# A change to a kernel

A Trainium2 kernel in Tile. Each change is traced through the code before it is run; then its result is given, and at the end why.

## The inputs

From the reference program:

~~~python
kernel_name = 'mk_sandwich_d1_jaxref_r8_993c89'
~~~

The reference program's inputs, by name, type and shape:

~~~text
L0_attn_hidden_states: float32 [32, 256, 128]
L0_attn_encoder_hidden_states: float32 [1, 256, 128]
L0_attn_scorer_logits: float32 [1, 256]
L0_attn_ln1_g: float32 [128]
L0_attn_ln1_b: float32 [128]
L0_attn_c_attn_w: float32 [128, 384]
L0_attn_c_attn_b: float32 [384]
L0_attn_attn_proj_w: float32 [128, 128]
L0_attn_attn_proj_b: float32 [128]
L0_attn_lnx_g: float32 [128]
L0_attn_lnx_b: float32 [128]
L0_attn_q_attn_w: float32 [128, 128]
L0_attn_q_attn_b: float32 [128]
L0_attn_x_kv_w: float32 [128, 256]
L0_attn_x_kv_b: float32 [256]
L0_attn_x_proj_w: float32 [128, 128]
L0_attn_x_proj_b: float32 [128]
L0_attn_ln2_g: float32 [128]
L0_attn_ln2_b: float32 [128]
L0_attn_fc_w: float32 [128, 512]
L0_attn_fc_b: float32 [512]
L0_attn_mlp_proj_w: float32 [512, 128]
L0_attn_mlp_proj_b: float32 [128]
L0_ffn_gate_w: float32 [128, 8]
L0_ffn_gate_b: float32 [8]
L0_ffn_sw1: float32 [1, 128, 256]
L0_ffn_sb1: float32 [1, 256]
L0_ffn_sw2: float32 [1, 128, 128]
L0_ffn_sb2: float32 [1, 128]
L0_ffn_rw1: float32 [8, 128, 256]
L0_ffn_rb1: float32 [8, 256]
L0_ffn_rw2: float32 [8, 128, 128]
L0_ffn_rb2: float32 [8, 128]
~~~

## The kernel

This version passes the check below. Parts that the changes do not touch are left out, as marked.

~~~python
from contextlib import ExitStack
import concourse.bass as bass
import concourse.tile as tile
from concourse import mybir
from concourse._compat import with_exitstack
from concourse.masks import make_identity
F32 = mybir.dt.float32
BF16 = mybir.dt.bfloat16
AF = mybir.ActivationFunctionType
ALU = mybir.AluOpType
AX = mybir.AxisListType
PSUM = bass.MemoryType.PSUM
P = 128
D = 128
S = 256
NH = 16
HD = 8
NG = 4
NJ = 4
FF = 512
NE = 8
EPS = 1e-5
SCALE = HD ** -0.5
NEG = -1e30
LAG = 13
V_BUFS = 4
QK_BUFS = 4
AHEAD = 8
SOON = 2
COLS = ["ln1_g", "ln1_b", "lnx_g", "lnx_b", "ln2_g", "ln2_b", "bq", "bk", "bqx", "bkx", "bv", "bvx"]
C_FC = len(COLS)
C_B1 = C_FC + FF // P
NCOL = C_B1 + 2 * (NE + 1)
R_BO, R_BOX, R_BM, R_SC = 0, D, 2 * D, 3 * D
R_GB = R_SC + S
NROW = R_GB + NE
@with_exitstack
def transformer_moe_kernel(ctx: ExitStack, tc: tile.TileContext, ins, out: bass.AP):
    nc = tc.nc
    x_in = ins["x"]
    NT = x_in.shape[0] // P
    NB = NT // 2
    const = ctx.enter_context(tc.tile_pool(name="const", bufs=1))
    h_all = const.tile([P, NT, D], F32, name="h_all")
    xv = x_in.rearrange("(n p) d -> p n d", p=P)
    cols = const.tile([P, NCOL], F32, name="cols")
    nc.scalar.dma_start(out=cols, in_=ins["cols"])
    rows = const.tile([P, NROW], F32, name="rows")
    def weight(name, shape, src, eng):
        t = const.tile(shape, F32, name=name)
        eng.dma_start(out=t, in_=src)
        return t
# ... lines 53 to 58 left out
    wqx = weight("wqx", [P, D], ins["q_attn_w"], nc.scalar)
    def col(i):
        return cols[:, i : i + 1]
    c_of = {n: col(i) for i, n in enumerate(COLS)}
    def row(at, n):
        return rows[:, at : at + n]
    ident = const.tile([P, P], F32, name="ident")
    make_identity(nc, ident)
    ident_b = const.tile([P, P], BF16, name="ident_b")
    make_identity(nc, ident_b)
    nhalf = const.tile([P, 4], F32, name="nhalf")
    nc.gpsimd.memset(nhalf, -0.5)
    strips = const.tile([P, 9 * P + 2 * 32], BF16, name="strips")
    eyes = strips[:, 0 : 9 * P].rearrange("p (a n) -> p a n", n=P)
    eye = eyes[:, 0:4, :]
    eye_q = {False: eye, True: eyes[:, 4:9, :]}
    tri_q, tri_k = strips[:, 9 * P : 9 * P + 32], strips[:, 9 * P + 32 : 9 * P + 64]
    q_spare = {cross: const.tile([HD, S], BF16, name=f"q_spare{int(cross)}") for cross in (False, True)}
    k_spare = const.tile([HD, 3, S], BF16, name="k_spare")
    parts = const.tile([1, 3, S], BF16, name="parts")
    mod32 = const.tile([P, 3 * NJ], F32, name="mod32")
    div32 = const.tile([P, 4], F32, name="div32")
    pick = const.tile([P, NJ, P], BF16, name="pick")
    def spares():
        for cross, t in q_spare.items():
            nc.gpsimd.memset(t, 0.0)
            nc.gpsimd.affine_select(out=t, in_=t, compare_op=ALU.is_ge, fill=NEG, base=2 * cross,
                                    pattern=[[1, S]], channel_multiplier=-32)
        nc.gpsimd.memset(q_spare[True][0:1], 1.0)
        nc.gpsimd.memset(k_spare, 0.0)
        first = k_spare[:, 0, :]
# ... lines 90 to 94 left out
    def diagonals():
        nc.gpsimd.memset(strips[0:32], 0.0)
        for t, n, base in ((eye, 4, 0), (eye_q[True], 5, -2)):
            nc.gpsimd.affine_select(out=t[0:32], in_=t[0:32], compare_op=ALU.not_equal, fill=1.0, base=base,
                                    pattern=[[32, n], [-1, P]], channel_multiplier=1)
        for t, m in ((tri_q, 1), (tri_k, -1)):
            nc.gpsimd.affine_select(out=t[0:32], in_=t[0:32], compare_op=ALU.is_ge, fill=NEG, base=0,
                                    pattern=[[-m, 32]], channel_multiplier=m)
        for g in range(1, NG):
            nc.sync.dma_start(out=strips[32 * g : 32 * g + 32], in_=strips[0:32])
    def logit_parts():
        left = const.tile([1, S], F32, name="left")
        nc.vector.tensor_scalar(left, rows[0:1, R_SC : R_SC + S], -3e38, None, ALU.max)
        for i in range(3):
            nc.vector.tensor_copy(parts[:, i, :], left)
            if i < 2:
                nc.vector.tensor_tensor(left, left, parts[:, i, :], ALU.subtract)
    def picks():
        nc.vector.tensor_reduce(
            mod32, ident.rearrange("p (t r) -> p r t", r=32)[:, 0 : 3 * NJ, :], AX.X, ALU.add)
        nc.vector.tensor_reduce(div32, ident.rearrange("p (t r) -> p t r", r=32), AX.X, ALU.add)
        pick_j = const.tile([P, NJ], F32, name="pick_j")
        nc.vector.tensor_reduce(pick_j, mod32.rearrange("p (t j) -> p j t", j=NJ), AX.X, ALU.add)
        nc.vector.tensor_copy(pick, pick_j.unsqueeze(2).to_broadcast([P, NJ, P]))
    bqs = const.tile([P, 2], F32, name="bqs")
# ... lines 120 to 122 left out
    def bank(name, dtype=F32, n=512):
        return rings["ps"].tile([P, n], dtype, tag="ps", name=name)
    out_bias = {cross: const.tile([P, 1, D], F32, name=f"out_bias{int(cross)}") for cross in (False, True)}
    def out_biases():
        for cross, name, w, at in ((False, "bv", wo, R_BO), (True, "bvx", wox, R_BOX)):
            wide = const.tile([P, P], F32, name=f"{name}_wide")
            nc.vector.tensor_copy(wide, c_of[name].to_broadcast([P, P]))
            pb = bank("pb")
            nc.tensor.matmul(pb[:, 0:D], lhsT=wide, rhs=w, start=True, stop=True)
            nc.vector.tensor_tensor(out_bias[cross][:, 0, :], pb[:, 0:D], row(at, D), ALU.add)
    def moments(pool, srcs, tag):
        n = len(srcs)
        st = pool.tile([P, n, 6], F32, tag=f"st{tag}", name="st")
        mv = pool.tile([P, n, 2], F32, tag=f"mv{tag}", name="mv")
        for i, s in enumerate(srcs):
            nc.vector.bn_stats(st[:, i, :], s)
            nc.vector.bn_aggr(mv[:, i, :], st[:, i, :])
        return mv
    def rsqrt(pool, mv, mul, add, tag):
        n = mv.shape[1]
        r = pool.tile([P, n], F32, tag=f"r{tag}", name="r")
        nc.gpsimd.tensor_scalar(r, mv[:, :, 1], mul, add, ALU.mult, ALU.add)
        nc.gpsimd.tensor_tensor(r, r, nhalf[:, 0:n], ALU.pow)
        return r
    def normed(dst, src, mv, r, i):
        nc.vector.tensor_scalar(dst, src, mv[:, i, 0:1], r[:, i : i + 1], ALU.subtract, ALU.mult)
    with ExitStack() as actx:
        rings["sc"] = actx.enter_context(tc.tile_pool(name="ps_sc", bufs=2, space=PSUM))
        rings["ps"] = actx.enter_context(tc.tile_pool(name="ps_a", bufs=4, space=PSUM))
        wk = actx.enter_context(tc.tile_pool(name="wk", bufs=3))
        wl = actx.enter_context(tc.tile_pool(name="wl", bufs=5))
        wtp = actx.enter_context(tc.tile_pool(name="wtp", bufs=1))
        kx = actx.enter_context(tc.tile_pool(name="kx", bufs=1))
        dram = actx.enter_context(tc.tile_pool(name="dram", bufs=1, space=bass.MemoryType.DRAM))
        def transposed(srcs, g, b, dst):
            pt = bank("pt_x")
            for i, s in enumerate(srcs):
                nc.tensor.transpose(pt[:, i * P : (i + 1) * P], s, ident)
            n = len(srcs) * P
            if g is None:
                nc.scalar.copy(dst, pt[:, 0:n])
            else:
                nc.scalar.activation(dst, pt[:, 0:n], AF.Identity, bias=b, scale=g)
        def query_rows(name):
            return dram.tile([NJ, 32, 4, S], BF16, name=name)
        def key_rows(name):
            return dram.tile([NJ, 32, 4, 3, S], BF16, name=name)
# ... lines 170 to 172 left out
        def fill_spare(d, src):
            n = len(src.shape) - 1
            if n == 1:
                to = d.rearrange("c (g d) i t -> d (c g) i t", d=HD)[:, :, 3, :]
                nc.sync.dma_start(out=to, in_=src.unsqueeze(1).to_broadcast([HD, NJ * NG, S]))
            else:
                to = d.rearrange("c (g d) i j t -> d (c g) i (j t)", d=HD)[:, :, 3, :]
                nc.sync.dma_start(out=to, in_=src.rearrange("d j t -> d (j t)").unsqueeze(1).to_broadcast([HD, NJ * NG, 3 * S]))
        def projected(*todo):
# ... lines 182 to 185 left out
            x = wk.tile([P, n, S], F32, tag="qk", name="qk", bufs=2)
            for i, (_, _, bias, scale, _) in enumerate(todo):
                nc.scalar.activation(x[:, i, :], pq[:, i * S : i * S + S], AF.Identity, bias=bias, scale=scale)
            p = wk.tile([P, n, 3, S], BF16, tag="qkp", name="qkp", bufs=2)
# ... lines 190 to 200 left out
        def load_queries(t, d):
            nc.sync.dma_start(out=t, in_=d.rearrange("c m i t -> (m i) c t"))
        def load_keys(t, d):
            nc.sync.dma_start(out=t.rearrange("p c j t -> p c (j t)"), in_=d.rearrange("c m i j t -> (m i) c (j t)"))
        qs = {cross: [kx.tile([P, NJ, S], BF16, name=f"qs{int(cross)}{i}") for i in range(QK_BUFS)]
              for cross in (False, True)}
        krs = [kx.tile([P, NJ, 3, S], BF16, name=f"kr{i}") for i in range(QK_BUFS)]
        krx = kx.tile([P, NJ, 3, S], BF16, name="krx")
        WINDOW = (0, 32, 82, 114)
        VW = 164
        def of_heads(t, n):
            return t.rearrange("p s (j x) -> p s j x", x=41)[:, :, :, 0:n]
        def values(w, xT, dst):
            pv = bank("pv")
            for t in range(2):
                nc.tensor.matmul(pv[:, t * D : (t + 1) * D], lhsT=xT[:, t * P : (t + 1) * P], rhs=w,
                                 start=True, stop=True)
            for t in range(2):
                nc.scalar.copy(of_heads(dst[:, t], HD),
                               pv[:, t * D : (t + 1) * D].rearrange("p (s j d) -> p s j d", j=NJ, d=HD))
        v_pads = [kx.tile([P, 2, NG, VW], F32, name=f"vpad{i}") for i in range(V_BUFS)]
        v_cross = kx.tile([P, 2, NG, VW], F32, name="vpadx")
        def value_frame(t):
            nc.vector.memset(t, 0.0)
            for kb in range(2):
                nc.vector.memset(of_heads(t[:, kb], HD + 1)[:, :, :, HD : HD + 1], 1.0)
        mps = {}
        for cross in (False, True):
            for qb in range(2):
                for i in range(2):
                    mps[cross, qb, i] = kx.tile([P, NG, 32], BF16, name=f"mparts{int(cross)}{qb}{i}")
        def max_frames(cross):
            for qb in range(2):
                for i in range(2):
                    nc.gpsimd.memset(mps[cross, qb, i], 0.0)
        encT = kx.tile([P, S], F32, name="encT")
        def encoder_rows():
            fill_spare(kx_rows, k_spare)
            to = kx_rows.rearrange("c (g d) i j t -> d (c g) i (j t)", d=HD)[0:1, :, 3, :]
            nc.sync.dma_start(out=to, in_=parts.rearrange("d j t -> d (j t)").unsqueeze(1).to_broadcast([1, NJ * NG, 3 * S]))
        def encoder_turned():
            transposed([enc[:, 0, :], enc[:, 1, :]], None, None, encT)
        def encoder_keys():
            projected((wkvx[:, 0:D], encT, c_of["bkx"], 1.0, kx_rows))
            load_keys(krx, kx_rows)
        def encoder_values():
            value_frame(v_cross)
            values(wkvx[:, D : 2 * D], encT, v_cross)
        held = {}
        def take(key, x):
            assert key not in held, key
            held[key] = x
        def give(key, x):
            assert held.pop(key) is x
        class Attention:
            def __init__(self, b, cross):
                self.b, self.cross = b, cross
                self.hs = [h_all[:, 2 * b + t, :] for t in range(2)]
                self.ms, self.mp, self.wts, self.avs, self.done = {}, {}, {}, {}, 0
            def load(self):
                self.x = wl.tile([P, 2, D], F32, tag="x", name="x")
                nc.sync.dma_start(out=self.x, in_=xv[:, 2 * self.b : 2 * self.b + 2, :])
            def spares(self):
                i = self.b % QK_BUFS
                fill_spare(q_rows[self.cross][i], q_spare[self.cross])
                if not self.cross:
                    fill_spare(k_rows[i], k_spare)
            def normed_in(self):
                self.xn = wk.tile([P, 2, D], F32, tag="xn", name="xn")
                if self.cross:
                    mv = moments(wk, self.hs, "a")
                    r = rsqrt(wk, mv, 1.0, EPS, "a")
                    for t in range(2):
                        normed(self.xn[:, t, :], self.hs[t], mv, r, t)
                else:
                    xs = [self.x[:, t, :] for t in range(2)]
                    mv = moments(wk, xs, "a")
                    r1 = rsqrt(wk, mv, 1.0, EPS, "a")
                    r2 = rsqrt(wk, mv, 1.0 + EPS, EPS * EPS, "b")
                    for t in range(2):
                        normed(self.xn[:, t, :], xs[t], mv, r2, t)
                        nc.gpsimd.tensor_scalar(self.hs[t], xs[t], mv[:, t, 0:1], r1[:, t : t + 1],
                                                ALU.subtract, ALU.mult)
            def biased(self):
                h = h_all[:, 2 * self.b : 2 * self.b + 2, :]
                nc.gpsimd.tensor_tensor(h, h, out_bias[self.cross].to_broadcast([P, 2, D]), ALU.add)
            def turned(self):
                self.xT = wk.tile([P, S], F32, tag="xT", name="xT")
                n = "lnx" if self.cross else "ln1"
                transposed([self.xn[:, 0, :], self.xn[:, 1, :]], c_of[n + "_g"], c_of[n + "_b"], self.xT)
            def projections(self):
                i = self.b % QK_BUFS
# ... lines 293 to 306 left out
            def values(self):
                take(("v", self.b % V_BUFS), self)
                self.vp = v_pads[self.b % V_BUFS]
                if self.b < V_BUFS:
                    value_frame(self.vp)
                values(wqkv[:, 2 * D : 3 * D], self.xT, self.vp)
            def query_halves(self):
                out = []
                for qb in range(2):
                    n = 4 if qb == 0 and not self.cross else 2
                    out += [(qb, range(j, j + n), gp) for j in range(0, NJ, n) for gp in range(2)]
                return out
            def maxima(self, qb, js, gp):
                nk = S if qb else (P + 2 if self.cross else P)
                n = len(js)
                if qb not in self.ms:
                    self.ms[qb] = wl.tile([P, NG, NJ], F32, tag="m", name="m")
                m = self.ms[qb]
                work = {}
                t4 = rings["sc"].tile([P, 2, 512], F32, tag="sc", name="sc")[:, :, 0 : n * nk].rearrange(
                    "p g (c k) -> p g c k", k=nk)
                for g in (2 * gp, 2 * gp + 1):
                    st = slice(32 * g, 32 * g + 32)
                    t3 = t4[:, g % 2]
                    todo = [(nk, t3[:, c, :], self.qs[st, j, qb * P : qb * P + P], self.kr[st, j, part, 0:nk],
# ... lines 332 to 338 left out
                def after():
                    nc.vector.tensor_reduce(m[:, 2 * gp : 2 * gp + 2, js[0] : js[0] + n], t4, AX.X, ALU.max, negate=True)
                return work, after
            def split(self, qb):
                m = self.ms[qb]
                mp = self.mp[qb] = mps[self.cross, qb, self.b % 2]
                r = wk.tile([P, NG, NJ], F32, tag="mr", name="mr")
                for i in range(3):
                    p = mp[:, :, NJ * i : NJ * i + NJ]
                    nc.gpsimd.tensor_copy(p, m if i == 0 else r)
                    if i < 2:
                        nc.gpsimd.tensor_tensor(r, m if i == 0 else r, p, ALU.subtract)
            def turned_maxima(self, qb):
                if qb == 0:
                    self.mT = wl.tile([P, S], BF16, tag="mT", name="mT")
                pt = bank("pt_m", BF16, P)
                nc.tensor.transpose(pt, self.mp[qb].rearrange("p g r -> p (g r)"), ident_b)
                nc.scalar.copy(self.mT[:, qb * P : qb * P + P], pt)
            def key_halves(self):
                out = []
                for kb in range(2):
                    n = 4 if kb and not self.cross else 2
                    out += [(kb, range(j, j + n), gp) for j in range(0, NJ, n) for gp in range(2)]
                return out
            def queries(self, kb):
                q0 = 0 if kb == 0 else (P - 2 if self.cross else P)
                return q0, S - q0
            def weights(self, kb, js, gp):
# ... lines 367 to 387 left out
                def after():
                    for g, t in tiles:
                        cols, bufs = (512, 18) if n * nq > 260 else (260, 8)
                        w = wtp.tile([P, cols], F32, tag=f"wt{cols}", name="wt", bufs=bufs)
                        nc.scalar.activation(w[:, 0 : n * nq], t, AF.Exp)
                        for c, j in enumerate(js):
                            self.wts[kb, g, j] = w[:, c * nq : (c + 1) * nq]
                    self.done += 1
                    if self.done == len(self.key_halves()):
                        give(("qs", self.cross, self.b % QK_BUFS), self)
                        if not self.cross:
                            give(("kr", self.b % QK_BUFS), self)
                return work, after
            def weighted(self, qb):
# ... lines 402 to 414 left out
                avs = self.avs[qb] = wk.tile([P, 2, P], F32, tag="avs", name="avs", bufs=6)
# ... lines 416 to 420 left out
            def back(self):
# ... lines 422 to 425 left out
                rec = wk.tile([P, 2, 2, NG, 2], F32, tag="rec", name="rec")
                self.a = wk.tile([P, 2, NG, NJ, HD], F32, tag="a", name="a")
# ... lines 428 to 433 left out
            def turned_back(self):
                pt = bank("pt_a")
                for t in range(2):
                    nc.tensor.transpose(pt[:, t * P : t * P + P],
                                        self.a[:, t].rearrange("p s j d -> p (s j d)"), ident)
                self.aT = wk.tile([P, S], F32, tag="aT", name="aT")
                nc.scalar.copy(self.aT, pt[:, 0:S])
            def joined(self):
                po = bank("po")
                for t in range(2):
                    nc.tensor.matmul(po[:, t * D : t * D + D], lhsT=self.aT[:, t * P : t * P + P],
                                     rhs=wox if self.cross else wo, start=True, stop=True)
                nc.vector.tensor_tensor(h_all[:, 2 * self.b : 2 * self.b + 2, :],
                                        po[:, 0 : 2 * D].rearrange("p (t d) -> p t d", t=2),
                                        h_all[:, 2 * self.b : 2 * self.b + 2, :], ALU.add)
        def issue(*works):
# ... lines 450 to 454 left out
            while todo:
                g = min(todo, key=lambda g: done[g])
                cost, dst, lhsT, rhs, start = todo[g].pop(0)
                done[g] += cost + 8
                nc.tensor.matmul(dst, lhsT=lhsT, rhs=rhs, start=start, stop=False, skip_group_check=True)
                if not todo[g]:
                    del todo[g]
        pairs = [(Attention(b, False), Attention(b, True)) for b in range(NB)]
        def planned(taken):
            extra, filled, by_query, by_key, first, joined, free = {}, {}, {}, {}, {}, {}, {}
            def on(step, f, *args):
                extra.setdefault(step, []).append((f, args))
            def full(step, cost, f, *args, reach=10):
                def price(e):
                    return max(0, filled.get(e, 0) + cost - 2.3) + 0.5 * (e in taken) + 0.02 * (e - step)
                e = min(range(step + step % 2, max(step + step % 2, step + reach) + 1, 2), key=price)
                filled[e] = filled.get(e, 0) + cost
                on(e, f, *args)
                return e
            def columns(step, f, *args):
                e = step + step % 2
                own.add(e)
                on(e, f, *args)
                return e
            own = set()
            at = begun = ended = 0
            cross = True
            while ended < NB:
                ready = ended < begun and first[ended] <= at
                cross = begun == NB or (ready and not cross) or begun - ended == AHEAD
                if cross:
                    x = pairs[ended][1]
                    at = max(at, first[ended])
                    ended += 1
                else:
                    x = pairs[begun][0]
                    begun += 1
                qk, v = (x.cross, "qk", x.b % QK_BUFS), (x.cross, "v", x.b % V_BUFS)
                at = max(at, free.get(qk, -99) + 10)
                at += at % 2
                halves, keys = x.query_halves(), x.key_halves()
                s = at
                at += len(halves)
                if not x.cross:
                    on(s - 28, x.load)
                lead = min(24, s - joined[x.b] - 2) if x.cross else 24
                on(s - lead, x.normed_in)
                if x.b < QK_BUFS:
                    on(s - 23, x.spares)
                on(s + 2, x.biased)
                e = max(s - lead + 4, free.get(qk, -99) - 2)
                e = full(e, 0.5, x.turned, reach=s - 10 - e)
                e = max(e + 2, free.get(qk, -99))
                e = full(e, 0.6 if x.cross else 1.1, x.projections, reach=s - 8 - e)
                assert e <= s - 8, (e, s)
                if not x.cross:
                    full(max(e + 2, free.get(v, -99)), 0.55, x.values)
                for i, h in enumerate(halves):
                    by_query[s + i] = (x, h)
                for qb in range(2):
                    last = s + max(i for i, h in enumerate(halves) if h[0] == qb)
                    on(last + 1, x.split, qb)
                    e = full(last + 3, 0.13, x.turned_maxima, qb, reach=s + LAG - last - 4)
                    assert e < s + LAG
                for i, h in enumerate(keys):
                    by_key[s + LAG + i] = (x, h)
                end = s + LAG + len(keys)
                free[qk] = end + 1
                half = end if x.cross else s + LAG + sum(h[0] == 0 for h in keys)
                e = columns(half + 1, x.weighted, 0)
                e = columns(max(e + 2, end + 1), x.weighted, 1)
                free[v] = e + 2
                e = full(e + 2, 0.5, x.back)
                e = full(e + 2, 0.25, x.turned_back)
                e = full(e + 2, 0.6, x.joined)
                joined[x.b] = e
                first[x.b] = e + (26 if x.b >= SOON else 16)
            on(-24, spares)
            on(-21, diagonals)
            on(-19, max_frames, False)
            on(-17, picks)
            on(-15, out_biases)
            full(-5, 0.5, encoder_turned, reach=2)
            on(-5, logit_parts)
            on(-4, encoder_rows)
            full(-2, 0.4, encoder_keys, reach=2)
            full(0, 0.4, encoder_values)
            on(2, max_frames, True)
            return extra, by_query, by_key, own
        own = set()
        for _ in range(4):
            extra, by_query, by_key, own = planned(own)
        with tc.manual_schedule(engines={mybir.EngineType.PE}):
            s = min(extra) // 2 * 2 - 1
            while s <= max(extra):
                works = []
                for t in (s, s + 1):
                    works += [x.maxima(*h) for x, h in [by_query[t]]] if t in by_query else []
                    works += [x.weights(*h) for x, h in [by_key[t]]] if t in by_key else []
                issue(*[w for w, _ in works])
                for _, after in works:
# ... lines 556 to 560 left out
    rings["ps"] = ctx.enter_context(tc.tile_pool(name="ps", bufs=8, space=PSUM))
    late = ctx.enter_context(tc.tile_pool(name="late", bufs=1))
    x_all = late.tile([P, NT, D], F32, name="x_all")
    wfc = late.tile([P, FF], F32, name="wfc")
    nc.sync.dma_start(out=wfc, in_=ins["fc_w"])
    wmlp = late.tile([P, FF // P, D], F32, name="wmlp")
    nc.sync.dma_start(out=wmlp, in_=ins["mlp_proj_w"].rearrange("(c p) d -> p c d", p=P))
    wgate = late.tile([P, NE], F32, name="wgate")
    nc.sync.dma_start(out=wgate, in_=ins["gate_w"])
    for i in range(0, NT, 8):
        nc.sync.dma_start(out=x_all[:, i : i + 8, :], in_=xv[:, i : i + 8, :])
    w1 = late.tile([P, NE + 1, 2 * D], F32, name="w1")
    w2 = late.tile([P, NE + 1, D], F32, name="w2")
    nc.sync.dma_start(out=w1[:, 0:NE, :], in_=ins["rw1"].rearrange("e d f -> d e f"))
    nc.sync.dma_start(out=w1[:, NE, :], in_=ins["sw1"])
    nc.sync.dma_start(out=w2[:, 0:NE, :], in_=ins["rw2"].rearrange("e f d -> f e d"))
    nc.sync.dma_start(out=w2[:, NE, :], in_=ins["sw2"])
    xnT = h_all.rearrange("p n d -> p (n d)")
    lg = late.tile([P, NT, NE], F32, name="lg")
    CH = 4
    NCH = NT // CH
    cwp = late.tile([P, NT, 32], BF16, name="cwp")
    nc.gpsimd.memset(cwp, 0.0)
    nc.gpsimd.memset(cwp[:, :, 3 * NE : 3 * NE + 1], 1.0)
    rank = late.tile([P, NE], F32, name="rank")
    for e in range(NE):
        nc.gpsimd.memset(rank[:, e : e + 1], float(NE - e))
    sel_e = late.tile([P, NE], F32, name="sel_e")
    nc.vector.tensor_reduce(
        sel_e, ident.rearrange("p (t r) -> p r t", r=32)[:, 0:NE, :], AX.X, ALU.add)
    for i in range(1, 3):
        more = late.tile([P, NE], F32, name=f"sel_{i}")
        nc.vector.tensor_reduce(
            more, ident.rearrange("p (t r) -> p r t", r=32)[:, NE * i : NE * i + NE, :], AX.X, ALU.add)
        nc.vector.tensor_tensor(sel_e, sel_e, more, ALU.add)
    sel = late.tile([P, NE, P], BF16, name="sel")
    nc.vector.tensor_copy(sel, sel_e.unsqueeze(2).to_broadcast([P, NE, P]))
    bias2 = late.tile([P, D], F32, name="bias2")
    nc.gpsimd.memset(bias2, 0.0)
    for t in range(4):
        for i in range(3):
            at = 32 * t + NE * i
            nc.sync.dma_start(out=bias2[at : at + NE, :], in_=ins["rb2"])
        nc.sync.dma_start(out=bias2[32 * t + 3 * NE : 32 * t + 3 * NE + 1, :], in_=ins["sb2"])
    bias3 = late.tile([P, 3, D], BF16, name="bias3")
    def in_parts(eng, dst, src):
        for i in range(3):
            eng.tensor_copy(dst[i], src)
            if i < 2:
                eng.tensor_tensor(src, src, dst[i], ALU.subtract)
    in_parts(nc.gpsimd, [bias3[:, i, :] for i in range(3)], bias2)
    GC = 4
    def choose(pool, k):
        n = GC * CH
        t0 = k * n
        def big_t(name):
            return pool.tile([P, n, NE], F32, tag=name, name=name)
        def small_t(name):
            return pool.tile([P, n], F32, tag=name, name=name)
        def bc(a):
            return a.unsqueeze(2).to_broadcast([P, n, NE])
        rank_b = rank.unsqueeze(1).to_broadcast([P, n, NE])
        def first_of(src, mx, name):
            at = big_t(f"at{name}")
            nc.vector.tensor_tensor(at, src, bc(mx), ALU.is_equal)
            nc.vector.tensor_tensor(at, at, rank_b, ALU.mult)
            top = small_t(f"top{name}")
            nc.vector.tensor_reduce(top, at, AX.X, ALU.max)
            one = big_t(f"one{name}")
            nc.vector.tensor_tensor(one, at, bc(top), ALU.is_equal)
            return one
        l = lg[:, t0 : t0 + n, :]
        mx1 = small_t("mx1")
        nc.vector.tensor_reduce(mx1, l, AX.X, ALU.max)
        pr = big_t("pr")
        nc.vector.tensor_tensor(pr, l, bc(mx1), ALU.subtract)
        nc.scalar.activation(pr, pr, AF.Exp)
        yield
        den = small_t("den")
        nc.vector.tensor_reduce(den, pr, AX.X, ALU.add)
        nc.vector.reciprocal(den, den)
        nc.vector.tensor_tensor(pr, pr, bc(den), ALU.mult)
        yield
        one1 = first_of(l, mx1, "1")
        yield
        rest = big_t("rest")
        nc.vector.scalar_tensor_tensor(rest, one1, NEG, l, ALU.mult, ALU.add)
        mx2 = small_t("mx2")
        nc.vector.tensor_reduce(mx2, rest, AX.X, ALU.max)
        yield
        one2 = first_of(rest, mx2, "2")
        nc.vector.tensor_tensor(one1, one1, one2, ALU.add)
        nc.vector.tensor_tensor(pr, pr, one1, ALU.mult)
        yield
        in_parts(nc.vector, [cwp[:, t0 : t0 + n, NE * i : NE * i + NE] for i in range(3)], pr)
    ch_ = ctx.enter_context(tc.tile_pool(name="choose", bufs=1))
    with ExitStack() as mctx:
        wk = mctx.enter_context(tc.tile_pool(name="wkm", bufs=3))
        gp_ = mctx.enter_context(tc.tile_pool(name="gelu", bufs=3))
        def shift(mv, r, tag):
            s = wk.tile([P, CH], F32, tag=f"s{tag}", name="s")
            nc.gpsimd.tensor_tensor(s, mv[:, :, 0], r, ALU.mult)
            nc.gpsimd.tensor_scalar(s, s, -1.0, None, ALU.mult)
            return s
        def tiles_of(t):
            return [t[:, i, :] for i in range(CH)]
        class Chunk:
            def __init__(self, c):
                self.c = c
                self.sl = slice(c * CH, c * CH + CH)
                self.hs = h_all[:, self.sl, :]
                self.xs = x_all[:, self.sl, :]
            def wide(self, name, bufs):
                return wk.tile([P, CH, D], F32, tag=name, name=name, bufs=bufs)
            def stats_in(self):
                mv = moments(wk, tiles_of(self.hs), "a")
                self.r = rsqrt(wk, mv, 1.0, EPS, "a")
                self.s = shift(mv, self.r, "a")
                self.xn = self.wide("xn", 2)
            def norm_in(self, i):
                nc.scalar.activation(self.xn[:, i, :], self.hs[:, i, :], AF.Identity,
                                     bias=self.s[:, i : i + 1], scale=self.r[:, i : i + 1])
            def residual(self):
                self.h3 = self.wide("h3", 6)
                nc.gpsimd.tensor_tensor(self.h3, self.hs, row(R_BM, D).unsqueeze(1).to_broadcast([P, CH, D]), ALU.add)
            def turned(self):
                pt = bank("pt")
                for i in range(CH):
                    nc.tensor.transpose(pt[:, i * P : (i + 1) * P], self.xn[:, i, :], ident)
                self.xT = wk.tile([P, CH * P], F32, tag="xT", name="xT")
                nc.scalar.activation(self.xT, pt, AF.Identity, bias=c_of["ln2_b"], scale=c_of["ln2_g"])
            def up(self, f):
                if f == 0:
                    self.g = gp_.tile([P, FF // P, CH * P], F32, tag="g", name="g")
                pf = bank("pf")
                nc.tensor.matmul(pf, lhsT=wfc[:, f * P : (f + 1) * P], rhs=self.xT, start=True, stop=True)
                nc.scalar.activation(self.g[:, f, :], pf, AF.Gelu_apprx_tanh, bias=col(C_FC + f))
            def down(self):
                po = bank("po").rearrange("p (i d) -> p i d", d=D)
                for i in range(CH):
                    for f in range(FF // P):
                        nc.tensor.matmul(po[:, i, :], lhsT=self.g[:, f, i * P : (i + 1) * P], rhs=wmlp[:, f, :],
                                         start=f == 0, stop=f == FF // P - 1)
                nc.vector.tensor_tensor(self.h3, po, self.h3, ALU.add)
                mv = moments(wk, tiles_of(self.h3), "b")
                self.r = rsqrt(wk, mv, 1.0, EPS, "b")
                self.s = shift(mv, self.r, "b")
            def norm_out(self, i):
                nc.scalar.activation(self.h3[:, i, :], self.h3[:, i, :], AF.Identity,
                                     bias=self.s[:, i : i + 1], scale=self.r[:, i : i + 1])
            def add(self):
                nc.gpsimd.tensor_tensor(self.xs, self.xs, self.h3, ALU.add)
            def stats_again(self):
                self.mv = moments(wk, tiles_of(self.xs), "c")
                self.r = rsqrt(wk, self.mv, 1.0, EPS, "c")
            def norm_again(self):
                self.xm = self.wide("xm", 2)
                for i in range(CH):
                    normed(self.xm[:, i, :], self.xs[:, i, :], self.mv, self.r, i)
            def turned_again(self):
                pt = bank("pt")
                for i in range(CH):
                    nc.tensor.transpose(pt[:, i * P : (i + 1) * P], self.xm[:, i, :], ident)
                nc.scalar.copy(xnT[:, self.c * CH * P : (self.c + 1) * CH * P], pt)
            def gate(self):
                pg = bank("pg")[:, 0 : CH * NE].rearrange("p (i e) -> p i e", e=NE)
                for i in range(CH):
                    t = self.c * CH + i
                    nc.tensor.matmul(pg[:, i, :], lhsT=xnT[:, t * P : (t + 1) * P], rhs=wgate, start=True, stop=True)
                nc.vector.tensor_tensor(
                    lg[:, self.sl, :], pg, row(R_GB, NE).unsqueeze(1).to_broadcast([P, CH, NE]), ALU.add)
        pieces = [(7, "norm_again"), (0, "stats_in")]
        for f in range(FF // P):
            pieces += [(3, "up", f), (1, "norm_in", f)]
        pieces += [(1, "residual"), (2, "turned"), (6, "stats_again"), (7, "turned_again")]
        pieces += [(5, "norm_out", i) for i in range(CH)]
        pieces += [(5, "add"), (4, "down"), (8, "gate")]
        chunks = [Chunk(c) for c in range(NCH)]
        chosen = [choose(ch_, k) for k in range(NCH // GC)]
        E = mybir.EngineType
        with tc.manual_schedule(engines={E.PE, E.Activation, E.DVE, E.Pool}):
            for s in range(NCH + 8):
                for at, piece, *args in pieces:
                    if 0 <= s - at < NCH:
                        getattr(chunks[s - at], piece)(*args)
                if s >= GC + 8:
                    next(chosen[0], None)
    hp = ctx.enter_context(tc.tile_pool(name="hp", bufs=2))
    wk = ctx.enter_context(tc.tile_pool(name="wke", bufs=3))
    ov = out.rearrange("(n p) d -> p n d", p=P)
    def experts(c):
        rhs = xnT[:, c * CH * P : (c + 1) * CH * P]
        pw = bank("pw", BF16, P)
        nc.tensor.transpose(pw, cwp[:, c * CH : (c + 1) * CH, :].rearrange("p t r -> p (t r)"), ident_b)
        cwd = wk.tile([P, CH, P], BF16, tag="cwd", name="cwd")
        nc.vector.tensor_tensor(
            cwd, pw.unsqueeze(1).to_broadcast([P, CH, P]),
            div32.unsqueeze(2).to_broadcast([P, CH, P]), ALU.mult)
        h = hp.tile([P, NE + 1, CH * P], F32, tag="h", name="h")
        for e in range(NE + 1):
            pa = bank("pa")
            pb = bank("pb")
            nc.tensor.matmul(pa, lhsT=w1[:, e, 0:D], rhs=rhs, start=True, stop=True)
            nc.tensor.matmul(pb, lhsT=w1[:, e, D : 2 * D], rhs=rhs, start=True, stop=True)
            sa = wk.tile([P, CH * P], F32, tag="sa", name="sa")
            nc.scalar.activation(sa, pa, AF.Silu, bias=col(C_B1 + 2 * e))
            nc.vector.scalar_tensor_tensor(h[:, e, :], pb, col(C_B1 + 2 * e + 1), sa, ALU.add, ALU.mult)
            if e < NE:
                pc = bank("pc")
                nc.tensor.matmul(pc, lhsT=sel[:, e, :], rhs=cwd.rearrange("p t q -> p (t q)"),
                                 start=True, stop=True)
                nc.vector.tensor_tensor(h[:, e, :], h[:, e, :], pc, ALU.mult)
        yield
        po = bank("po").rearrange("p (i d) -> p i d", d=D)
        for i in range(CH):
            for e in range(NE + 1):
                nc.tensor.matmul(po[:, i, :], lhsT=h[:, e, i * P : (i + 1) * P], rhs=w2[:, e, :],
                                 start=e == 0, stop=False)
            for j in range(3):
                nc.tensor.matmul(po[:, i, :], lhsT=cwd[:, i, :], rhs=bias3[:, j, :], start=False, stop=j == 2)
        mv = moments(wk, [po[:, i, :] for i in range(CH)], "d")
        r = rsqrt(wk, mv, 1.0, EPS, "d")
        y = wk.tile([P, CH, D], F32, tag="y", name="y")
        for i in range(CH):
            normed(y[:, i, :], po[:, i, :], mv, r, i)
        nc.gpsimd.tensor_tensor(y, y, x_all[:, c * CH : (c + 1) * CH, :], ALU.add)
        nc.sync.dma_start(out=ov[:, c * CH : (c + 1) * CH, :], in_=y)
    for _ in chosen[0]:
        pass
    running, c = [], 0
    while c < NCH or running:
        if c < NCH:
            if c % GC == 1 and c // GC + 1 < NCH // GC:
                for _ in chosen[c // GC + 1]:
                    pass
            running.append(experts(c))
            c += 1
        running = [s for s in running if next(s, "end") != "end"]
def kernel(**inputs):
    import numpy as np
    import concourse.bacc as bacc
    from concourse.bass_utils import run_bass_kernel_spmd
    a = {k.replace("L0_attn_", "").replace("L0_ffn_", ""): np.asarray(v) for k, v in inputs.items()}
    shape = a["hidden_states"].shape
    def halves(b):
        return [b[..., i : i + P].reshape(-1, P) for i in range(0, b.shape[-1], P)]
    turn = np.arange(D).reshape(NG, NJ, HD).transpose(1, 0, 2).reshape(-1)
    turn_w = {"c_attn": 2, "q_attn": 1, "x_kv": 1}
    for n, k in turn_w.items():
        order = np.concatenate([i * D + turn for i in range(k)] + [np.arange(k * D, a[n + "_b"].shape[-1])])
        a[n + "_w"], a[n + "_b"] = a[n + "_w"][:, order], a[n + "_b"][order]
    qkv_b, kvx_b = halves(a["c_attn_b"]), halves(a["x_kv_b"])
    named = {n: a[n].reshape(1, P) for n in COLS if n in a}
    named |= {"bq": qkv_b[0], "bk": qkv_b[1], "bqx": a["q_attn_b"].reshape(1, P), "bkx": kvx_b[0], "bv": qkv_b[2], "bvx": kvx_b[1]}
    packed = [named[n] for n in COLS] + halves(a["fc_b"])
    b1 = np.concatenate([a["rb1"], a["sb1"]])
    packed.append(b1.reshape(2 * (NE + 1), P))
    rows = [a["attn_proj_b"], a["x_proj_b"], a["mlp_proj_b"], a["scorer_logits"], a["gate_b"]]
    given = {
        "x": a["hidden_states"].reshape(-1, D),
        "enc": a["encoder_hidden_states"].reshape(-1, D),
        "cols": np.concatenate(packed).T,
        "rows": np.concatenate([r.reshape(-1) for r in rows]),
        "sw1": a["sw1"][0],
        "sw2": a["sw2"][0],
        "sb2": a["sb2"],
    }
    for n in ("c_attn_w", "attn_proj_w", "q_attn_w", "x_kv_w", "x_proj_w", "fc_w", "mlp_proj_w", "gate_w",
              "rw1", "rw2", "rb2"):
        given[n] = a[n]
    nc = bacc.Bacc("TRN2", target_bir_lowering=False, num_devices=1)
    arrays, ins = {}, {}
    for name, v in given.items():
        v = np.ascontiguousarray(v)
        arrays[f"in_{name}_dram"] = v
        ins[name] = nc.dram_tensor(f"in_{name}_dram", v.shape, mybir.dt.from_np(v.dtype), kind="ExternalInput").ap()
    o = nc.dram_tensor("out_dram", given["x"].shape, F32, kind="ExternalOutput").ap()
    with tile.TileContext(nc) as tc:
        transformer_moe_kernel(tc, ins, o)
    r = run_bass_kernel_spmd(nc, [arrays], core_ids=[0])
    return r.results[0]["out_dram"].reshape(shape)
~~~

## The check

Each version is built for the chip and then run in the instruction-level simulator with its race detector on. The run must end, and the outputs must be finite and agree with the reference within bounds. A version can fail by a data race, a semaphore race, a deadlock, NaN or inf, wrong values, a read of memory that it has not written, or a refusal by the build. The simulator fills memory that was never written with NaN and refuses most reads of bytes that still belong to an earlier tile. Tile gives a tile its slot at its first write; tiles of one tag take their slots in the order in which the code first writes them, while other ready work may be reordered; a deadlock over slots is found when the kernel is built.

## Change 1, to the kernel above

~~~diff
--- before.py
+++ after.py
@@ -22,7 +22,7 @@
 EPS = 1e-5
 SCALE = HD ** -0.5
 NEG = -1e30
-LAG = 13
+LAG = 15
 V_BUFS = 4
 QK_BUFS = 4
 AHEAD = 8
@@ -68,6 +68,9 @@
     make_identity(nc, ident_b)
     nhalf = const.tile([P, 4], F32, name="nhalf")
     nc.gpsimd.memset(nhalf, -0.5)
+    phalf = const.tile([P, 2, 2], F32, name="halves")
+    nc.gpsimd.memset(phalf[:, 0, :], 0.5)
+    nc.gpsimd.memset(phalf[:, 1, :], -0.5)
     strips = const.tile([P, 9 * P + 2 * 32], BF16, name="strips")
     eyes = strips[:, 0 : 9 * P].rearrange("p (a n) -> p a n", n=P)
     eye = eyes[:, 0:4, :]
@@ -275,15 +278,20 @@
                 else:
                     xs = [self.x[:, t, :] for t in range(2)]
                     mv = moments(wk, xs, "a")
-                    r1 = rsqrt(wk, mv, 1.0, EPS, "a")
-                    r2 = rsqrt(wk, mv, 1.0 + EPS, EPS * EPS, "b")
+                    r = wk.tile([P, 2, 2], F32, tag="rab", name="r")
+                    ratio, r2 = r[:, 0, :], r[:, 1, :]
+                    nc.vector.tensor_scalar(r2, mv[:, :, 1], 1.0 + EPS, EPS * EPS, ALU.mult, ALU.add)
+                    nc.vector.tensor_scalar(ratio, mv[:, :, 1], 1.0, EPS, ALU.mult, ALU.add)
+                    nc.vector.reciprocal(ratio, ratio)
+                    nc.vector.tensor_tensor(ratio, ratio, r2, ALU.mult)
+                    nc.gpsimd.tensor_tensor(r, r, phalf, ALU.pow)
                     for t in range(2):
                         normed(self.xn[:, t, :], xs[t], mv, r2, t)
-                        nc.gpsimd.tensor_scalar(self.hs[t], xs[t], mv[:, t, 0:1], r1[:, t : t + 1],
-                                                ALU.subtract, ALU.mult)
+                        nc.vector.scalar_tensor_tensor(self.hs[t], self.xn[:, t, :], ratio[:, t : t + 1],
+                                                       out_bias[False][:, 0, :], ALU.mult, ALU.add)
             def biased(self):
                 h = h_all[:, 2 * self.b : 2 * self.b + 2, :]
-                nc.gpsimd.tensor_tensor(h, h, out_bias[self.cross].to_broadcast([P, 2, D]), ALU.add)
+                nc.gpsimd.tensor_tensor(h, h, out_bias[True].to_broadcast([P, 2, D]), ALU.add)
             def turned(self):
                 self.xT = wk.tile([P, S], F32, tag="xT", name="xT")
                 n = "lnx" if self.cross else "ln1"
@@ -501,7 +509,8 @@
                 on(s - lead, x.normed_in)
                 if x.b < QK_BUFS:
                     on(s - 23, x.spares)
-                on(s + 2, x.biased)
+                if x.cross:
+                    on(s + 2, x.biased)
                 e = max(s - lead + 4, free.get(qk, -99) - 2)
                 e = full(e, 0.5, x.turned, reach=s - 10 - e)
                 e = max(e + 2, free.get(qk, -99))
@@ -514,7 +523,7 @@
                 for qb in range(2):
                     last = s + max(i for i, h in enumerate(halves) if h[0] == qb)
                     on(last + 1, x.split, qb)
-                    e = full(last + 3, 0.13, x.turned_maxima, qb, reach=s + LAG - last - 4)
+                    e = full(last + 4, 0.13, x.turned_maxima, qb, reach=s + LAG - 3 - last - 4)
                     assert e < s + LAG
                 for i, h in enumerate(keys):
                     by_key[s + LAG + i] = (x, h)
@@ -531,15 +540,15 @@
                 first[x.b] = e + (26 if x.b >= SOON else 16)
             on(-24, spares)
             on(-21, diagonals)
-            on(-19, max_frames, False)
+            on(-3, max_frames, False)
             on(-17, picks)
-            on(-15, out_biases)
+            on(-23, out_biases)
             full(-5, 0.5, encoder_turned, reach=2)
             on(-5, logit_parts)
             on(-4, encoder_rows)
             full(-2, 0.4, encoder_keys, reach=2)
             full(0, 0.4, encoder_values)
-            on(2, max_frames, True)
+            on(8, max_frames, True)
             return extra, by_query, by_key, own
         own = set()
         for _ in range(4):
@@ -585,16 +594,6 @@
     rank = late.tile([P, NE], F32, name="rank")
     for e in range(NE):
         nc.gpsimd.memset(rank[:, e : e + 1], float(NE - e))
-    sel_e = late.tile([P, NE], F32, name="sel_e")
-    nc.vector.tensor_reduce(
-        sel_e, ident.rearrange("p (t r) -> p r t", r=32)[:, 0:NE, :], AX.X, ALU.add)
-    for i in range(1, 3):
-        more = late.tile([P, NE], F32, name=f"sel_{i}")
-        nc.vector.tensor_reduce(
-            more, ident.rearrange("p (t r) -> p r t", r=32)[:, NE * i : NE * i + NE, :], AX.X, ALU.add)
-        nc.vector.tensor_tensor(sel_e, sel_e, more, ALU.add)
-    sel = late.tile([P, NE, P], BF16, name="sel")
-    nc.vector.tensor_copy(sel, sel_e.unsqueeze(2).to_broadcast([P, NE, P]))
     bias2 = late.tile([P, D], F32, name="bias2")
     nc.gpsimd.memset(bias2, 0.0)
     for t in range(4):
@@ -651,6 +650,7 @@
         one2 = first_of(rest, mx2, "2")
         nc.vector.tensor_tensor(one1, one1, one2, ALU.add)
         nc.vector.tensor_tensor(pr, pr, one1, ALU.mult)
+        nc.vector.tensor_copy(lg[:, t0 : t0 + n, :], pr)
         yield
         in_parts(nc.vector, [cwp[:, t0 : t0 + n, NE * i : NE * i + NE] for i in range(3)], pr)
     ch_ = ctx.enter_context(tc.tile_pool(name="choose", bufs=1))
@@ -745,57 +745,82 @@
                         getattr(chunks[s - at], piece)(*args)
                 if s >= GC + 8:
                     next(chosen[0], None)
-    hp = ctx.enter_context(tc.tile_pool(name="hp", bufs=2))
+    hp = ctx.enter_context(tc.tile_pool(name="hp", bufs=4))
     wk = ctx.enter_context(tc.tile_pool(name="wke", bufs=3))
     ov = out.rearrange("(n p) d -> p n d", p=P)
-    def experts(c):
-        rhs = xnT[:, c * CH * P : (c + 1) * CH * P]
-        pw = bank("pw", BF16, P)
-        nc.tensor.transpose(pw, cwp[:, c * CH : (c + 1) * CH, :].rearrange("p t r -> p (t r)"), ident_b)
-        cwd = wk.tile([P, CH, P], BF16, tag="cwd", name="cwd")
-        nc.vector.tensor_tensor(
-            cwd, pw.unsqueeze(1).to_broadcast([P, CH, P]),
-            div32.unsqueeze(2).to_broadcast([P, CH, P]), ALU.mult)
-        h = hp.tile([P, NE + 1, CH * P], F32, tag="h", name="h")
-        for e in range(NE + 1):
-            pa = bank("pa")
-            pb = bank("pb")
+    ON_ACT = (2, 4, 6)
+    class Experts:
+        def __init__(self, c):
+            self.c, self.h = c, {}
+            self.tiles = range(c * CH, c * CH + CH)
+        def spread(self):
+            pw = bank("pw", BF16, P)
+            nc.tensor.transpose(pw, cwp[:, self.c * CH : (self.c + 1) * CH, :].rearrange("p t r -> p (t r)"), ident_b)
+            self.cwd = wk.tile([P, CH, P], BF16, tag="cwd", name="cwd")
+            nc.vector.tensor_tensor(
+                self.cwd, pw.unsqueeze(1).to_broadcast([P, CH, P]),
+                div32.unsqueeze(2).to_broadcast([P, CH, P]), ALU.mult)
+        def up(self, e):
+            rhs = xnT[:, self.c * CH * P : (self.c + 1) * CH * P]
+            pa, pb = bank("pa"), bank("pb")
             nc.tensor.matmul(pa, lhsT=w1[:, e, 0:D], rhs=rhs, start=True, stop=True)
             nc.tensor.matmul(pb, lhsT=w1[:, e, D : 2 * D], rhs=rhs, start=True, stop=True)
             sa = wk.tile([P, CH * P], F32, tag="sa", name="sa")
             nc.scalar.activation(sa, pa, AF.Silu, bias=col(C_B1 + 2 * e))
-            nc.vector.scalar_tensor_tensor(h[:, e, :], pb, col(C_B1 + 2 * e + 1), sa, ALU.add, ALU.mult)
-            if e < NE:
-                pc = bank("pc")
-                nc.tensor.matmul(pc, lhsT=sel[:, e, :], rhs=cwd.rearrange("p t q -> p (t q)"),
-                                 start=True, stop=True)
-                nc.vector.tensor_tensor(h[:, e, :], h[:, e, :], pc, ALU.mult)
-        yield
-        po = bank("po").rearrange("p (i d) -> p i d", d=D)
-        for i in range(CH):
-            for e in range(NE + 1):
-                nc.tensor.matmul(po[:, i, :], lhsT=h[:, e, i * P : (i + 1) * P], rhs=w2[:, e, :],
-                                 start=e == 0, stop=False)
-            for j in range(3):
-                nc.tensor.matmul(po[:, i, :], lhsT=cwd[:, i, :], rhs=bias3[:, j, :], start=False, stop=j == 2)
-        mv = moments(wk, [po[:, i, :] for i in range(CH)], "d")
-        r = rsqrt(wk, mv, 1.0, EPS, "d")
-        y = wk.tile([P, CH, D], F32, tag="y", name="y")
-        for i in range(CH):
-            normed(y[:, i, :], po[:, i, :], mv, r, i)
-        nc.gpsimd.tensor_tensor(y, y, x_all[:, c * CH : (c + 1) * CH, :], ALU.add)
-        nc.sync.dma_start(out=ov[:, c * CH : (c + 1) * CH, :], in_=y)
+            h = self.h[e] = hp.tile([P, CH * P], F32, tag="h", name="h")
+            nc.vector.scalar_tensor_tensor(h, pb, col(C_B1 + 2 * e + 1), sa, ALU.add, ALU.mult)
+        def down(self, e):
+            h = self.h.pop(e)
+            po = bank("po").rearrange("p (i d) -> p i d", d=D)
+            for i in range(CH):
+                nc.tensor.matmul(po[:, i, :], lhsT=h[:, i * P : (i + 1) * P], rhs=w2[:, e, :], start=True, stop=e < NE)
+                if e == NE:
+                    for j in range(3):
+                        nc.tensor.matmul(po[:, i, :], lhsT=self.cwd[:, i, :], rhs=bias3[:, j, :], start=False, stop=j == 2)
+            if e == NE:
+                self.y = wk.tile([P, CH, D], F32, tag="y", name="y", bufs=2)
+                nc.scalar.copy(self.y, po)
+            elif e in ON_ACT:
+                z = wk.tile([P, CH, D], F32, tag="z", name="z", bufs=4)
+                for i, t in enumerate(self.tiles):
+                    nc.scalar.activation(z[:, i, :], po[:, i, :], AF.Copy, scale=lg[:, t, e : e + 1])
+                if e == ON_ACT[0]:
+                    self.z = z
+                else:
+                    nc.gpsimd.tensor_tensor(self.z, self.z, z, ALU.add)
+            else:
+                for i, t in enumerate(self.tiles):
+                    nc.vector.scalar_tensor_tensor(self.y[:, i, :], po[:, i, :], lg[:, t, e : e + 1], self.y[:, i, :],
+                                                   ALU.mult, ALU.add)
+        def end(self):
+            nc.vector.tensor_tensor(self.y, self.y, self.z, ALU.add)
+            mv = moments(wk, [self.y[:, i, :] for i in range(CH)], "d")
+            r = rsqrt(wk, mv, 1.0, EPS, "d")
+            for i in range(CH):
+                normed(self.y[:, i, :], self.y[:, i, :], mv, r, i)
+            sl = slice(self.c * CH, (self.c + 1) * CH)
+            nc.gpsimd.tensor_tensor(self.y, self.y, x_all[:, sl, :], ALU.add)
+            nc.sync.dma_start(out=ov[:, sl, :], in_=self.y)
     for _ in chosen[0]:
         pass
-    running, c = [], 0
-    while c < NCH or running:
-        if c < NCH:
-            if c % GC == 1 and c // GC + 1 < NCH // GC:
-                for _ in chosen[c // GC + 1]:
-                    pass
-            running.append(experts(c))
-            c += 1
-        running = [s for s in running if next(s, "end") != "end"]
+    order = [NE] + list(range(NE))
+    ways = [(x, e) for x in map(Experts, range(NCH)) for e in order]
+    LATE = 2
+    with tc.manual_schedule(engines={mybir.EngineType.PE}):
+        for k in range(len(ways) + LATE):
+            if k < len(ways):
+                x, e = ways[k]
+                if e == NE:
+                    if x.c % GC == 1 and x.c // GC + 1 < NCH // GC:
+                        for _ in chosen[x.c // GC + 1]:
+                            pass
+                    x.spread()
+                x.up(e)
+            if k >= LATE:
+                x, e = ways[k - LATE]
+                x.down(e)
+                if e == order[-1]:
+                    x.end()
 def kernel(**inputs):
     import numpy as np
     import concourse.bacc as bacc
~~~

### Trace

1. The diff in order:
 - `LAG` goes from 13 to 15, which shifts every key step.
 - New const tile `phalf` [128,2,2] F32, two Pool memsets.
 - `normed_in` (self): tiles `ra` and `rb` give way to one tile `rab` [P,2,2]. `hs` is now written on DVE from `xn`, `ratio` and `out_bias[False][:, 0, :]`.
 - `biased` uses only `out_bias[True]` and is planned only for cross blocks.
 - `turned_maxima` starts at `last + 4`, with reach shortened by 3.
 - `max_frames(False)` moves -19 to -3, `out_biases` -15 to -23, `max_frames(True)` 2 to 8.
 - `sel_e`, `more` and `sel` are removed. `choose` copies `pr` into `lg`.
 - The expert phase becomes class `Experts`: tags `h` (4), `sa` (3), `z` (4), `y` (2), `cwd` (3), banks `pa`, `pb`, `po`, `pw`, with PE in manual order and `LATE = 2`.

2. Arithmetic of `normed_in`. `r2` holds var(1+EPS)+EPS², and `ratio` holds r2raw/(var+EPS). The pow by `phalf` gives ratio^0.5 and r2^-0.5. Then xn·ratio = (x−mean)·r2raw^-0.5·(r2raw/(var+EPS))^0.5 = (x−mean)(var+EPS)^-0.5, the old `r1` result. Both halves of `r` are written before the pow, and `phalf` is fully written by two memsets traced much earlier. The values are right if `out_bias[False]` is there.

3. Who writes `out_bias[False]` before the first read? The only writer is `out_biases`: `nc.vector.tensor_tensor(out_bias[cross][:, 0, :], pb[:, 0:D], row(at, D), ALU.add)`. It is planned by `on(-23, out_biases)`. The reader now sits in `normed_in`, planned by `on(s - lead, x.normed_in)`.

4. The first trip of `planned`, by hand. `at = begun = ended = 0`. `ready` is False since 0 < 0 fails. `cross` is `begun == NB` (False), or `ready and ...` (False), or 0 == 8 (False). So x is `pairs[0][0]`. `free.get(qk, -99) + 10` is -89, so `at` stays 0, is even, and `s = 0`. `lead` is 24 for a self block. `load` goes to -28 and `normed_in` to -24. That is one step before -23.

5. Does the issuing loop join or reverse the two steps? `min(extra)` is -28, so `s = -28 // 2 * 2 - 1 = -29`. Each trip handles `s` and `s + 1`. With a stride of two the pairs are (-29,-28), (-27,-26), (-25,-24), (-23,-22), so -24 and -23 fall in different trips. The tail of that loop is left out, but the steps ascend, and any ascending walk calls `normed_in` of block 0 before `out_biases`. The four replannings change only `taken`, which enters `price` in `full`; `on` uses it nowhere.

6. Could scheduling rescue the order? The dependencies are recorded from the order in which instructions are traced. At the DVE `scalar_tensor_tensor` of block 0 no write of `out_bias0` has been traced, so no edge makes that read wait for one. The later write would be the one held behind the read. `manual_schedule` covers PE only, and reordering other work cannot create the missing read-after-write edge. Nothing else fills `out_bias0`: it is a bare `const.tile`, with no memset and no DMA. In the earlier version the first reader was `biased` at step 2, after -15. For block 1, `s` is 6 (six query halves), `normed_in` is at -18, after -23; the fault is confined to block 0.

7. `turned_maxima` under the new lag. Self, s=0: qb 1 has last 5, so the start is 9, rounded to 10, and reach 15-3-5-4=3 bounds the range to 10 or 12, below 15. Cross: last 7, start 11 to 12, reach 1, giving 12. The assertion holds.

8. `max_frames`. The first self `split` is at step 2, after -3. The first cross block is planned no earlier than `first[0]`, which follows block 0's end at 0+15+6=21, so step 8 precedes it. Both frames are zeroed in time.

9. Is `lg` overwritten while a reader still needs logits? `one1`, `rest` and `pr` are formed before the copy, and the exit code of `choose` reads only `pr`. Group 0 is drained before the experts; group c//4+1 is drained at c%4==1, before its first chunk. `lg` then carries chosen probabilities where `down` reads them.

10. Expert slots. `h` of trip k is read at trip k+2, so three are live of four. `z` takes three tiles per chunk; the next chunk's second `z` is written only after `end` of the earlier chunk has been traced. `y` is written by e == NE first, as `order` begins with NE, so the DVE accumulations find data. Trip by trip the banks take `pa`, `pb`, `po` and one `pw` per chunk out of eight, each with its reader traced right away.

11. The down matmuls. For e < NE each `i` is a single start/stop group; for e == NE each `i` opens with start and closes with `j == 2` before the next. The Trainium skill's PSUM page says a first matmul clears bits of the whole bank, not data, so finished neighbours keep their sums. Pool touches only `self.z`, `z`, `y` and `x_all`, all SBUF. The removed `sel` has no remaining reader.

12. Weighing: the expert rewrite holds on the printed lines. Certain on every schedule is the read of `out_bias0` at step -24, before its only write at -23. The forecast is a read of memory that was never written, met in block 0's self attention; a NaN reaching `h_all` would only be its consequence.

Verdict before the run: it reads memory that it has not written, or goes out of bounds (chance of passing: 7 in 100).

### Result

The version read memory that it had not written, or went out of bounds.

~~~text
RuntimeError: Attempt to read data for sbuf tensor out_bias0_101 (id: 28) accessed memory that's uninitialized
~~~

## Trying a fix

Steps 3 to 6 hold. The message's tensor `out_bias0_101` is the tile `out_bias0`, read at step -24 and first written at -23. The repair can put `out_biases` in a trip before the pair (-25, -24); -27 does so without resting on the left-out order inside a trip.

~~~diff
--- before.py
+++ after.py
@@ -543,5 +543,5 @@
             on(-3, max_frames, False)
             on(-17, picks)
-            on(-23, out_biases)
+            on(-27, out_biases)
             full(-5, 0.5, encoder_turned, reach=2)
             on(-5, logit_parts)
~~~

Step -27 falls in the trip (-27, -26), so both bias writes are traced before block 0 reads `out_bias0`, and later blocks come later still. The first step stays -28, and `on` does not feed `price`, so no other step moves. Two `pb` banks are now taken first, out of four, each with its reader traced at once. What remains is a fault that the early stop hid, in the new lag or in the rewritten expert phase, neither of which looks wrong. Chance of passing: 86 in 100.

The patched version passed the check.

The run confirms that `out_bias0` is written before block 0 reads it, and that nothing behind the early stop fails the check; the patched version was not run on a chip. The patch cures the fault and keeps the whole change. Step -28, in the trip before, would serve too. The forecast's "now taken first" suggests a change where there is none: the earliest other bank is `turned`'s, at -20 or later, so both `pb` banks already came first at -23.

## Why change 1 failed

The deciding rule is Tile's: a read waits only for writes already traced, so here the later write has to wait for the read.

In the original kernel the first reader was `biased` at `s + 2`, step 2, after `on(-15, out_biases)`.

A chip would be harmed too: by the code, block 0's residual would take whatever bytes that SBUF held. Not run.

The trace in hindsight. The forecast was right, and by the real cause. Steps 3 to 6 decided it.

Step 11 is false in "Pool touches only `self.z`, `z`, `y` and `x_all`": `end` also calls `rsqrt`, whose two `nc.gpsimd` instructions touch `r`, `mv` and `nhalf`. These are SBUF too, so its conclusion that Pool meets no PSUM stands. Step 9 is too narrow in "reads only `pr`": the closing `in_parts` also reads back the `cwp` slices it has just written, in `eng.tensor_tensor(src, src, dst[i], ALU.subtract)`. It reads no logits, so that conclusion stands as well.

Step 5 leaned on the omitted tail of the issuing loop, assuming an ascending walk; the message agrees with that. The recounts in steps 7 and 8 hold: range 10 or 12 for self, 12 for cross, end at 21.

The patched version differs from the failing one only in the step of `out_biases`, so it settles in the simulator the doubts closed about `choose` and the matmul groups.

To carry over. When a change adds or moves a read of a tile, or moves its write, compute the step of the earliest read (here the first block's) and compare it with the step that writes the tile, including which trip of the issuing loop each falls in.
